# Shorter start-up and a rebalanced unit loop: first table split shared between engines, constants built differently, one evacuation chunk and the part sums moved

A Trainium2 kernel in raw Bass, reviewed for correctness before it was run.

## The reference

~~~python
import numpy as np
import jax
import jax.numpy as jnp
def _softmax(x, axis=-1):
    return jax.nn.softmax(x, axis=axis)
def _gelu(x):
    return jax.nn.gelu(x, approximate=True)
def _silu(x):
    return jax.nn.silu(x)
def _sigmoid(x):
    return jax.nn.sigmoid(x)
def _layernorm(x, axis=-1, eps=1e-05):
    m = jnp.mean(x, axis=axis, keepdims=True)
    v = jnp.var(x, axis=axis, keepdims=True)
    return (x - m) / jnp.sqrt(v + eps)
def _scatter_add(tgt, idx, src, axis=0):
    return tgt.at[idx].add(src)
def _segment_sum(src, seg, n):
    return jax.ops.segment_sum(src, seg, n)
kernel_name = 'mk_rec_standalone_d1_rec_r8_338394'
def setup_inputs(seed: int=0):
    np.random.seed(seed)
    _w = jnp.asarray
    def _rec_inputs():
        import jax
        import jax.numpy as jnp
        _rk = jax.random.key(seed)
        r_dense_features = -0.000520686 + 1.00062 * jax.random.normal(jax.random.fold_in(_rk, 1), (2048, 512), jnp.float32)
        r_sparse_features = jax.random.randint(jax.random.fold_in(_rk, 2), (26, 2048, 50), 0, 12500, jnp.int32)
        return (r_dense_features, r_sparse_features)
    r_dense_features, r_sparse_features = _rec_inputs()
    def _L0_rec_setup():
        import jax, jax.numpy as jnp
        import numpy as np
        NUM_TABLES = 26
        NUM_EMB = 12500
        EMB_DIM = 64
        DENSE_DIM = 512
        BATCH = 512
        BAG = 50
        HIDDEN_OUT = 512
        def _mlp(x, w1, b1, w2, b2):
            h = jax.nn.relu(x @ w1.T + b1)
            return jax.nn.relu(h @ w2.T + b2)
        key = jax.random.key(seed)
        ks = jax.random.split(key, 12)
        dense_features = jax.random.normal(ks[0], (BATCH, DENSE_DIM), dtype=jnp.float32)
        sparse_features = jax.random.randint(ks[1], (NUM_TABLES, BATCH, BAG), 0, NUM_EMB, dtype=jnp.int64)
        emb_tables = jax.random.normal(ks[2], (NUM_TABLES, NUM_EMB, EMB_DIM), dtype=jnp.float32) * 0.01
        d_w1 = jax.random.normal(ks[3], (DENSE_DIM, DENSE_DIM), dtype=jnp.float32) * (1.0 / np.sqrt(DENSE_DIM))
        d_b1 = jnp.zeros((DENSE_DIM,), dtype=jnp.float32)
        d_w2 = jax.random.normal(ks[4], (EMB_DIM, DENSE_DIM), dtype=jnp.float32) * (1.0 / np.sqrt(DENSE_DIM))
        d_b2 = jnp.zeros((EMB_DIM,), dtype=jnp.float32)
        feat_dim = EMB_DIM * NUM_TABLES + EMB_DIM
        o_w1 = jax.random.normal(ks[5], (HIDDEN_OUT, feat_dim), dtype=jnp.float32) * (1.0 / np.sqrt(feat_dim))
        o_b1 = jnp.zeros((HIDDEN_OUT,), dtype=jnp.float32)
        o_w2 = jax.random.normal(ks[6], (1, HIDDEN_OUT), dtype=jnp.float32) * (1.0 / np.sqrt(HIDDEN_OUT))
        o_b2 = jnp.zeros((1,), dtype=jnp.float32)
        return dict(dense_features=dense_features, sparse_features=sparse_features, emb_tables=emb_tables, d_w1=d_w1, d_b1=d_b1, d_w2=d_w2, d_b2=d_b2, o_w1=o_w1, o_b1=o_b1, o_w2=o_w2, o_b2=o_b2)
    _L0_rec_all = _L0_rec_setup()
    _L0_rec_in = {k: v for k, v in _L0_rec_all.items() if k in ('emb_tables', 'd_w1', 'd_b1', 'd_w2', 'd_b2', 'o_w1', 'o_b1', 'o_w2', 'o_b2')}
    del _L0_rec_all
    return {'r_dense_features': r_dense_features, 'r_sparse_features': r_sparse_features, 'L0_rec_emb_tables': _L0_rec_in['emb_tables'], 'L0_rec_d_w1': _L0_rec_in['d_w1'], 'L0_rec_d_b1': _L0_rec_in['d_b1'], 'L0_rec_d_w2': _L0_rec_in['d_w2'], 'L0_rec_d_b2': _L0_rec_in['d_b2'], 'L0_rec_o_w1': _L0_rec_in['o_w1'], 'L0_rec_o_b1': _L0_rec_in['o_b1'], 'L0_rec_o_w2': _L0_rec_in['o_w2'], 'L0_rec_o_b2': _L0_rec_in['o_b2']}
def reference(r_dense_features, r_sparse_features, L0_rec_emb_tables, L0_rec_d_w1, L0_rec_d_b1, L0_rec_d_w2, L0_rec_d_b2, L0_rec_o_w1, L0_rec_o_b1, L0_rec_o_w2, L0_rec_o_b2):
    import jax
    import jax.numpy as jnp
    def _L0_rec_ref(dense_features, sparse_features, emb_tables, d_w1, d_b1, d_w2, d_b2, o_w1, o_b1, o_w2, o_b2):
        import jax, jax.numpy as jnp
        import numpy as np
        NUM_TABLES = 26
        NUM_EMB = 12500
        EMB_DIM = 64
        DENSE_DIM = 512
        BATCH = 512
        BAG = 50
        HIDDEN_OUT = 512
        def _mlp(x, w1, b1, w2, b2):
            h = jax.nn.relu(x @ w1.T + b1)
            return jax.nn.relu(h @ w2.T + b2)
        dense_x = _mlp(dense_features, d_w1, d_b1, d_w2, d_b2)
        pooled = jax.vmap(lambda tbl, idx: jnp.take(tbl, idx, axis=0).sum(axis=1))(emb_tables, sparse_features)
        B = dense_features.shape[0]
        emb_x = jnp.transpose(pooled, (1, 0, 2)).reshape(B, -1)
        features = jnp.concatenate([dense_x, emb_x], axis=1)
        logits = _mlp(features, o_w1, o_b1, o_w2, o_b2)
        return logits
    y = _L0_rec_ref(r_dense_features, r_sparse_features, L0_rec_emb_tables, L0_rec_d_w1, L0_rec_d_b1, L0_rec_d_w2, L0_rec_d_b2, L0_rec_o_w1, L0_rec_o_b1, L0_rec_o_w2, L0_rec_o_b2)
    return y
_drawn_inputs = setup_inputs
def setup_inputs(seed=0):
    import zlib
    import numpy as np
    out = dict(_drawn_inputs(seed))
    spreads = {'L0_rec_d_b1': (0.0, 0.1), 'L0_rec_d_b2': (0.0, 0.1), 'L0_rec_o_b1': (0.0, 0.1)}
    factors = {}
    for name, (base, spread) in spreads.items():
        noise = np.random.default_rng([zlib.crc32(name.encode()), seed]).standard_normal(out[name].shape)
        drawn = base * np.exp(spread * noise) if base else spread * noise
        out[name] = jnp.asarray(drawn.astype(out[name].dtype))
    for name, factor in factors.items():
        out[name] = (out[name] * factor).astype(out[name].dtype)
    return out
~~~

## The kernel before

This version passed the check below.

~~~python
from contextlib import ExitStack
import concourse.bass as bass
from concourse import mybir
P = 128
ALU = mybir.AluOpType
ACT = mybir.ActivationFunctionType
AXX = mybir.AxisListType.X
F32 = mybir.dt.float32
BF16 = mybir.dt.bfloat16
U16 = mybir.dt.uint16
I32 = mybir.dt.int32
def build(nc, dense, sparse, tables, d_w1, d_b1, d_w2, d_b2, o_w1, o_b1, o_w2, o_b2, out):
    NT, NV, D = tables.shape
    _, NB, BAG = sparse.shape
    DI = dense.shape[1]
    HID = o_w1.shape[0]
    FEAT = o_w1.shape[1]
    assert NB % (2 * 8 * P) == 0 and NT % 2 == 0 and FEAT == D * (NT + 1) and 2 * D == P
    assert 2 * BAG <= P and HID == 512 and DI == 512
    LOW = -(-NV // P)
    TAIL = NV - (P - 1) * LOW
    UNITS = NB // P
    PAIRS = P // 2
    CHUNKS = 8
    CP = PAIRS // CHUNKS
    BLK = PAIRS // 4
    SLOTS = 3
    PARTS = 3 * D
    QK = NB // 2 // P
    HALF = 64
    BIAS_ROW = HALF + BAG
    K1 = BIAS_ROW + 2
    OFFSET = 0x4B00
    PAD = 1 << 14
    UT = NT * UNITS
    LOOPED = NT - 4
    DVE_CHUNKS = [7]
    ACT_CHUNKS = [c for c in range(CHUNKS) if c not in DVE_CHUNKS]
    NA, ND = len(ACT_CHUNKS), len(DVE_CHUNKS)
    scratch = nc.dram_tensor("pooled_scratch", [NB, NT * D], F32).ap()
    sparse_v = sparse.rearrange("t (k q s) j -> t q k (s j)", q=P, k=QK, s=2)
    with ExitStack() as ctx:
        def sb(name, shape, dt):
            return ctx.enter_context(nc.sbuf_tensor(name, shape, dt))
        def sem(name):
            return ctx.enter_context(nc.semaphore(name))
        parts = sb("parts", [P, 2, LOW, PARTS], BF16)
        rawbuf = sb("rawbuf", [P, 4 * FEAT], F32)
        raw = rawbuf[:, 0:LOW * D].rearrange("p (l d) -> p l d", d=D)
        counts = sb("counts", [P, 2, LOW, P], BF16)
        hot_high = sb("hot_high", [P, 2, BLK, P, 2], BF16)
        hot_low = sb("hot_low", [P, 2, BLK, LOW, 2], BF16)
        idx_raw = sb("idx_raw", [P, QK, 2, BAG], I32)
        idx_pad = sb("idx_pad", [P, QK, 2, HALF], U16)
        idx_t = sb("idx_t", [P, 2, QK * P], U16)
        high = sb("high", [P, 2, QK * P], U16)
        low = sb("low", [P, 2, QK * P], U16)
        iota_i = sb("iota_i", [P, P, 2], I32)
        iota = sb("iota", [P, P, 2], U16)
        ident_b = sb("ident_b", [P, P], BF16)
        ident_f = sb("ident_f", [P, P], F32)
        act_bias = sb("act_bias", [P, 1], F32)
        pooled = sb("pooled", [P, 2, D], F32)
        b1 = sb("b1", [P, 4], F32)
        b2 = sb("b2", [D, 1], F32)
        ob1 = sb("ob1", [P, 4], F32)
        ob2 = sb("ob2", [1, 1], F32)
        ow2 = sb("ow2", [P, 4], F32)
        y = sb("y", [1, 512], F32)
        slots = ctx.enter_context(nc.psum_tensor("slots", [P, SLOTS, 2, 512], F32))
        acc = [ctx.enter_context(nc.psum_tensor(f"acc{i}", [P, 512], F32)) for i in range(2)]
        idx_ps = slots[:, 2, 0, :].bitcast(BF16)
        consts_ready = sem("consts_ready")
        idx_loaded = sem("idx_loaded")
        idx_padded = sem("idx_padded")
        idx_transposed = sem("idx_transposed")
        idx_copied = sem("idx_copied")
        idx_split = sem("idx_split")
        table_loaded = sem("table_loaded")
        table_split = sem("table_split")
        ident_set = sem("ident_set")
        pool_turn = sem("pool_turn")
        raw_set = sem("raw_set")
        bias_set = sem("bias_set")
        digit_set = sem("digit_set")
        low_hot = sem("low_hot")
        hot_ready = sem("hot_ready")
        chunk_counted = sem("chunk_counted")
        act_evacuated = sem("act_evacuated")
        dve_evacuated = sem("dve_evacuated")
        unit_summed = sem("unit_summed")
        parts_added = sem("parts_added")
        stored = [sem(f"stored{i}") for i in range(2)]
        biases_loaded = sem("biases_loaded")
        w_loaded = sem("w_loaded")
        dw_loaded = sem("dw_loaded")
        nat_loaded = sem("nat_loaded")
        bank_transposed = sem("bank_transposed")
        act_copied = sem("act_copied")
        dve_copied = sem("dve_copied")
        product_ready = sem("product_ready")
        layer_out = sem("layer_out")
        y_stored = sem("y_stored")
        block = ctx.enter_context(nc.Block())
        flat = parts[:, :, :, :].rearrange("p a l c -> p (a l c)").bitcast(F32)
        NBLK = NT // 2 + 1
        o1 = 0
        ow1_t = flat[:, o1:o1 + NBLK * HID].rearrange("p (b o) -> p b o", b=NBLK)
        o1 += NBLK * HID
        dw1_t = flat[:, o1:o1 + 4 * DI].rearrange("p (b o) -> p b o", b=4)
        o1 += 4 * DI
        dw2_t = flat[:, o1:o1 + 4 * D].rearrange("p (b o) -> p b o", b=4)
        o1 += 4 * D
        feat_t = flat[:, o1:o1 + (NBLK - 1) * 512].rearrange("p (b n) -> p b n", n=512)
        o1 += (NBLK - 1) * 512
        assert o1 <= LOW * PARTS
        dense_hid = hot_high[:, :, :, :, :].rearrange("p a b c e -> p (a b c e)").bitcast(F32)
        hid = dense_hid[:, 4 * 512:8 * 512].rearrange("p (b n) -> p b n", n=512)
        dense_hid = dense_hid[:, 0:4 * 512].rearrange("p (b n) -> p b n", n=512)
        spare = hot_low[:, :, :, :, :].rearrange("p a b c e -> p (a b c e)").bitcast(F32)
        dense_out = spare[0:D, 0:512]
        dw2_n = spare[0:D, 512:1024]
        cflat = counts[:, :, :, :].rearrange("p a l c -> p (a l c)").bitcast(F32)
        feat_n = cflat[:, 0:4 * NT * D].rearrange("p (b f) -> p b f", b=4)
        x_n = cflat[:, 4 * NT * D:4 * NT * D + 4 * DI].rearrange("p (b f) -> p b f", b=4)
        x_t = cflat[:, 4 * NT * D + 4 * DI:4 * NT * D + 8 * DI].rearrange("p (b n) -> p b n", b=4)
        assert 4 * NT * D + 8 * DI <= LOW * P
        ow1_n = rawbuf[:, 0:4 * FEAT].rearrange("p (b f) -> p b f", b=4)
        dw1_n = feat_n[:, :, 0:DI]
        SUPERS = NB // 512
        SPLITS = 8
        CONSTS = 5 + 2 * 4
        W_BANKS = NBLK + 4 + 2
        X_BANKS = 4 + NBLK - 1
        def unit(tp, par, g2, k):
            return (2 * tp + par) * UNITS + 2 * g2 + k
        def last_user(c):
            return (0, c - SLOTS) if c >= SLOTS else (1, max(e for e in range(CHUNKS) if e % SLOTS == c))
        def chunk_src(c):
            return slots[:, c % SLOTS, :, :].rearrange("p b n -> p (b n)").bitcast(U16) \
                .rearrange("p (i l s) -> p l i s", i=CP, s=2)[:, 0:LOW, :, :]
        def chunk_dst(k, c):
            return counts[:, k, :, 2 * CP * c:2 * CP * (c + 1)].rearrange("p l (i s) -> p l i s", s=2)
        def mlp_bank(i):
            return slots[:, (i % 4) // 2, i % 2, :]
        def weight_copy(i):
            if i < NBLK:
                rows = D if i == 0 else P
                return mlp_bank(i)[0:rows, :], ow1_t[0:rows, i, :]
            if i < NBLK + 4:
                return mlp_bank(i), dw1_t[:, i - NBLK, :]
            j = 2 * (i - NBLK - 4)
            return mlp_bank(i)[:, 0:2 * D], dw2_t[:, j:j + 2, :].rearrange("p b o -> p (b o)")
        def input_dst(i):
            return x_t[:, i, :] if i < 4 else feat_t[:, i - 4, :]
        @block.sync
        def _(sp):
            def load_idx(t):
                sp.dma_start(idx_raw[:, :, :, :].rearrange("p k s j -> p k (s j)"), sparse_v[t]).then_inc(idx_loaded, 16)
            def load_table(t):
                for a, b in ((0, 112), (112, P - 1)):
                    sp.dma_start(raw[a:b, :, :], tables[t][a * LOW:b * LOW, :].rearrange("(p l) d -> p l d", l=LOW)) \
                      .then_inc(table_loaded, 16)
                sp.dma_start(raw[P - 1:P, 0:TAIL, :], tables[t][(P - 1) * LOW:NV, :].unsqueeze(0)).then_inc(table_loaded, 16)
            def store(t, u, row, k):
                sp.wait_ge(parts_added, u + 1)
                sp.dma_start(scratch[bass.ds(row, P), bass.ds(t * D, D)], pooled[:, k, :]).then_inc(stored[k], 16)
            def table(tp, par, idx=True, load=True):
                t = 2 * tp + par
                if load:
                    sp.wait_ge(table_split, SPLITS * (t + 1))
                    load_table(t + 1)
                if idx:
                    sp.wait_ge(idx_padded, t + 3)
                    load_idx(t + 3)
                with sp.Fori(0, UNITS // 2) as g2:
                    for k in range(2):
                        store(t, unit(tp, par, g2, k), (2 * g2 + k) * P, k)
            load_idx(0)
            sp.wait_ge(raw_set, 1)
            load_table(0)
            for t in (1, 2):
                sp.wait_ge(idx_padded, t)
                load_idx(t)
            sp.dma_start(b1[:, :], d_b1.rearrange("(b p) -> p b", p=P), allow_slow_non_contiguous=True).then_inc(biases_loaded, 16)
            sp.dma_start(b2[:, :], d_b2.rearrange("(p a) -> p a", a=1)).then_inc(biases_loaded, 16)
            sp.dma_start(ob1[:, :], o_b1.rearrange("(b p) -> p b", p=P), allow_slow_non_contiguous=True).then_inc(biases_loaded, 16)
            sp.dma_start(ob2[:, :], o_b2.rearrange("(p a) -> p a", a=1)).then_inc(biases_loaded, 16)
            sp.dma_start(ow2[:, :], o_w2.rearrange("a (b p) -> p (a b)", p=P), allow_slow_non_contiguous=True).then_inc(biases_loaded, 16)
            with sp.Fori(0, LOOPED // 2) as tp:
                table(tp, 0)
                table(tp, 1)
            for t in range(LOOPED, NT):
                if t == NT - 1:
                    sp.wait_ge(table_split, SPLITS * NT)
                    sp.dma_start(ow1_n[:, :, :], o_w1.rearrange("(b p) f -> p b f", p=P)).then_inc(w_loaded, 16)
                table(t // 2, t % 2, idx=t + 3 < NT, load=t + 1 < NT)
            sp.wait_ge(unit_summed, UT)
            sp.dma_start(dw1_n[:, :, :], d_w1.rearrange("(b p) f -> p b f", p=P)).then_inc(dw_loaded, 16)
            sp.dma_start(dw2_n[:, :], d_w2[:, :]).then_inc(dw_loaded, 16)
            sp.wait_ge(stored[0], 16 * UT // 2)
            sp.wait_ge(stored[1], 16 * UT // 2)
            def load_super(s):
                sp.dma_start(x_n[:, :, :], dense[bass.ds(s * 512, 512), :].rearrange("(b p) f -> p b f", p=P)).then_inc(nat_loaded, 16)
                sp.dma_start(feat_n[:, :, :], scratch[bass.ds(s * 512, 512), :].rearrange("(b p) f -> p b f", p=P)).then_inc(nat_loaded, 16)
            with sp.Fori(0, SUPERS) as s:
                sp.wait_ge(bank_transposed, W_BANKS + X_BANKS * s)
                load_super(s)
            sp.wait_ge(y_stored, 16 * SUPERS)
        @block.gpsimd
        def _(pool):
            n_const = 0
            def step(ins):
                nonlocal n_const
                n_const += 1
                ins.then_inc(consts_ready, 1)
                pool.wait_ge(consts_ready, n_const)
            def pad_idx(t):
                pool.wait_ge(idx_loaded, 16 * (t + 1))
                pool.sem_inc(pool_turn, 1)
                pool.tensor_copy(idx_pad[:, :, :, 0:BAG], idx_raw[:, :, :, :]).then_inc(idx_padded, 1)
            pool.memset(raw[96:P, TAIL:LOW, :], 0.0).then_inc(raw_set, 1)
            pool.wait_ge(raw_set, 1)
            step(pool.memset(idx_pad[:, :, :, :], PAD))
            pad_idx(0)
            step(pool.memset(ident_b[:, :], 0.0))
            step(pool.affine_select(out=ident_b[:, :], in_=ident_b[:, :], compare_op=ALU.not_equal, fill=1.0,
                                    base=0, pattern=[[-1, P]], channel_multiplier=1))
            step(pool.iota(iota_i[:, :, :], pattern=[[1, P], [0, 2]], base=0, channel_multiplier=0))
            step(pool.tensor_copy(iota[:, :, :], iota_i[:, :, :]))
            tail = slice(96, P)
            for b in range(2):
                step(pool.memset(hot_high[tail, b, :, :, :], 1.0))
                step(pool.memset(hot_low[tail, b, :, :, :], 0.0))
                for row, value in ((BIAS_ROW, float(1 << 23)), (BIAS_ROW + 1, float(OFFSET))):
                    rows = hot_low[tail, b, :, :, :].rearrange("p b l e -> p (b l e)")
                    step(pool.affine_select(out=rows, in_=rows, compare_op=ALU.not_equal, fill=value,
                                            base=96 - row, pattern=[[0, BLK * LOW * 2]], channel_multiplier=1))
            assert n_const == CONSTS
            pool.memset(ident_f[:, :], 0.0).then_inc(ident_set, 1)
            pool.wait_ge(ident_set, 1)
            pool.affine_select(out=ident_f[:, :], in_=ident_f[:, :], compare_op=ALU.not_equal, fill=1.0,
                               base=0, pattern=[[-1, P]], channel_multiplier=1).then_inc(ident_set, 1)
            pool.wait_ge(ident_set, 2)
            def split_table(t, par, t_static):
                pool.wait_ge(table_loaded, 48 * (t + 1))
                if not (t_static is not None and t_static < 2):
                    pool.wait_ge(unit_summed, UNITS * (t - 1))
                for n, rows in enumerate((slice(0, LOW // 2), slice(LOW // 2, LOW))):
                    x = raw[:, rows, :]
                    hi, mid, lo = (parts[:, par, rows, i * D:(i + 1) * D] for i in range(3))
                    at = SPLITS * t + 4 * n
                    pool.sem_inc(pool_turn, 1)
                    pool.tensor_copy(hi, x).then_inc(table_split, 1)
                    pool.wait_ge(table_split, at + 1)
                    pool.tensor_tensor(x, x, hi, ALU.subtract).then_inc(table_split, 1)
                    pool.wait_ge(table_split, at + 2)
                    pool.sem_inc(pool_turn, 1)
                    pool.tensor_copy(mid, x).then_inc(table_split, 1)
                    pool.wait_ge(table_split, at + 3)
                    pool.tensor_tensor(lo, x, mid, ALU.subtract).then_inc(table_split, 1)
                    pool.wait_ge(table_split, at + 4)
            for t in (1, 2):
                pool.wait_ge(idx_transposed, t)
                pad_idx(t)
            split_table(0, 0, 0)
            def table(tp, par, t_static=None, split=True, idx=True):
                t = 2 * tp + par
                if split:
                    split_table(t + 1, 1 - par, None if t_static is None else t_static + 1)
                if idx:
                    pool.wait_ge(idx_transposed, t + 3)
                    pad_idx(t + 3)
            table(0, 0, 0)
            table(0, 1, 1)
            with pool.Fori(1, LOOPED // 2) as tp:
                table(tp, 0)
                table(tp, 1)
            for t in range(LOOPED, NT):
                table(t // 2, t % 2, t, split=t + 1 < NT, idx=t + 3 < NT)
        @block.tensor
        def _(pe):
            def transpose_idx(t):
                pe.wait_ge(idx_padded, t + 1)
                if not isinstance(t, int) or t > 0:
                    pe.wait_ge(idx_copied, t)
                for k in range(QK):
                    last = pe.transpose(idx_ps[:, k * P:(k + 1) * P],
                                        idx_pad[:, k, :, :].rearrange("p s j -> p (s j)").bitcast(BF16), ident_b[:, :])
                last.then_inc(idx_transposed, 1)
            def count_chunk(v, c, first=False, copied=None):
                hf = c // (CHUNKS // 2)
                if c % (CHUNKS // 2) == 0:
                    pe.wait_ge(hot_ready, 2 * v + hf + 1)
                back, lc = last_user(c)
                if not (first and back):
                    who, n, at = (act_evacuated, NA, ACT_CHUNKS) if lc in ACT_CHUNKS else (dve_evacuated, ND, DVE_CHUNKS)
                    pe.wait_ge(who, n * (v - back) + at.index(lc) + 1)
                if c == 2 and copied is not None:
                    pe.wait_ge(idx_copied, copied)
                for i in range(CP):
                    r = CP * c + i - hf * (PAIRS // 2)
                    last = pe.matmul(slots[:, c % SLOTS, i // 4, (i % 4) * P:(i % 4) * P + LOW],
                                     hot_high[0:K1, hf, r // 2, :, r % 2], hot_low[0:K1, hf, r // 2, :, r % 2],
                                     start=True, stop=True)
                last.then_inc(chunk_counted, 1)
            def sum_steps(v, k, tpar, lo, hi):
                for l in range(lo, hi):
                    last = pe.matmul(acc[k][:, 0:PARTS], counts[:, k, l, :], parts[:, tpar, l, :],
                                     start=(l == 0), stop=(l == LOW - 1))
                if hi == LOW:
                    last.then_inc(unit_summed, 1)
            CUT = [0, 0, 14, 28, 42, 56, 70, 84, LOW]
            def iteration(u, k, tpar, t, copied, more=True):
                for c in range(CHUNKS):
                    if more:
                        count_chunk(u + 1, c, copied=copied)
                    if CUT[c] == 0 and CUT[c + 1] > 0:
                        pe.wait_ge(table_split, SPLITS * (t + 1))
                        pe.wait_ge(act_evacuated, NA * (u + 1))
                        pe.wait_ge(dve_evacuated, ND * (u + 1))
                    sum_steps(u, k, tpar, CUT[c], CUT[c + 1])
            def table(tp, par, idx=True, last=False):
                t = 2 * tp + par
                if idx:
                    pe.wait_ge(act_evacuated, NA * unit(tp, par, 0, 0) + ACT_CHUNKS.index(5) + 1)
                    transpose_idx(t + 2)
                copied = t + 3 if idx else None
                loop = UNITS // 2 - (1 if last else 0)
                with pe.Fori(0, loop) as g2:
                    for k in range(2):
                        iteration(unit(tp, par, g2, k), k, par, t, copied)
                if last:
                    iteration(UT - 2, 0, par, t, copied)
                    iteration(UT - 1, 1, par, t, copied, more=False)
            pe.wait_ge(consts_ready, CONSTS)
            transpose_idx(0)
            transpose_idx(1)
            for c in range(CHUNKS):
                count_chunk(0, c, first=True, copied=2)
            with pe.Fori(0, LOOPED // 2) as tp:
                table(tp, 0)
                table(tp, 1)
            for t in range(LOOPED, NT):
                table(t // 2, t % 2, idx=t + 2 < NT, last=t == NT - 1)
            def tbank(i):
                return slots[:, (i % 4) // 2, i % 2, :]
            def transposed(i, prior_act, prior_dve, blocks, rows):
                need = (i - 4) // 2 + 1 if i >= 4 else 0
                done, prior = (act_copied, prior_act) if i % 2 == 0 else (dve_copied, prior_dve)
                if not (isinstance(prior, int) and prior + need == 0):
                    pe.wait_ge(done, prior + need)
                for j, src in enumerate(blocks):
                    n = src.shape[0]
                    last = pe.transpose(tbank(i)[0:rows, j * n:(j + 1) * n], src, ident_f[0:n, 0:n])
                last.then_inc(bank_transposed, 1)
            pe.wait_ge(ident_set, 2)
            pe.wait_ge(w_loaded, 16)
            pe.wait_ge(parts_added, UT)
            n = 0
            for b in range(NBLK):
                cols = slice(0, D) if b == 0 else slice(D + P * (b - 1), D + P * b)
                transposed(n, 0, 0, [ow1_n[:, o, cols] for o in range(4)], D if b == 0 else P)
                n += 1
            pe.wait_ge(dw_loaded, 32)
            for b in range(4):
                transposed(n, 0, 0, [dw1_n[:, o, b * P:(b + 1) * P] for o in range(4)], P)
                n += 1
            for half in range(2):
                transposed(n, 0, 0, [dw2_n[:, (2 * half + j) * P:(2 * half + j + 1) * P] for j in range(2)], P)
                n += 1
            assert n == W_BANKS and W_BANKS % 2 == 0
            pe.wait_ge(biases_loaded, 80)
            out_bank = [slots[:, 2, 0, :], slots[:, 2, 1, :], acc[0][:, :], acc[1][:, :]]
            OUTS = 10
            with pe.Fori(0, SUPERS) as s:
                pe.wait_ge(nat_loaded, 32 * (s + 1))
                for i in range(X_BANKS):
                    src = [x_n[:, b, i * P:(i + 1) * P] for b in range(4)] if i < 4 else \
                          [feat_n[:, b, (i - 4) * P:(i - 3) * P] for b in range(4)]
                    transposed(i, W_BANKS // 2 + (X_BANKS + 1) // 2 * s, W_BANKS // 2 + X_BANKS // 2 * s, src, P)
                def product(m, terms, rows, after=None):
                    if m >= 4:
                        pe.wait_ge(layer_out, OUTS * s + m - 3)
                    for i, (w, x, wait) in enumerate(terms):
                        if wait is not None:
                            pe.wait_ge(layer_out, OUTS * s + wait)
                        last = pe.matmul(out_bank[m % 4][0:rows, :], w, x, start=(i == 0), stop=(i == len(terms) - 1))
                    last.then_inc(product_ready, 1)
                pe.wait_ge(act_copied, W_BANKS // 2 + (X_BANKS + 1) // 2 * (s + 1))
                pe.wait_ge(dve_copied, W_BANKS // 2 + X_BANKS // 2 * (s + 1))
                for o in range(4):
                    product(o, [(dw1_t[:, b, o * P:(o + 1) * P], x_t[:, b, :], None) for b in range(4)], P)
                product(4, [(dw2_t[:, b, :], dense_hid[:, b, :], b + 1) for b in range(4)], D)
                for o in range(4):
                    product(5 + o, [(ow1_t[:, b, o * P:(o + 1) * P], feat_t[:, b - 1, :], None) for b in range(1, NBLK)]
                            + [(ow1_t[0:D, 0, o * P:(o + 1) * P], dense_out, 5)], P)
                product(9, [(ow2[:, b:b + 1], hid[:, b, :], 6 + b) for b in range(4)], 1)
        @block.scalar
        def _(act):
            def copy_idx(t, tpar, ever=True):
                act.wait_ge(idx_transposed, t + 1)
                if ever:
                    act.wait_ge(idx_split, t - 1)
                act.activation(idx_t[:, tpar, :], idx_ps.bitcast(U16), ACT.Copy).then_inc(idx_copied, 1)
            def evacuate(v, k):
                for c in ACT_CHUNKS:
                    act.wait_ge(chunk_counted, CHUNKS * v + c + 1)
                    act.activation(chunk_dst(k, c), chunk_src(c), ACT.Identity, bias=act_bias[:, 0:1]).then_inc(act_evacuated, 1)
            def table(tp, par, idx=True, last=False):
                t = 2 * tp + par
                if idx:
                    copy_idx(t + 2, par)
                with act.Fori(0, UNITS // 2 - (1 if last else 0)) as g2:
                    evacuate(unit(tp, par, g2, 0) + 1, 1)
                    evacuate(unit(tp, par, g2, 1) + 1, 0)
                if last:
                    evacuate(UT - 1, 1)
            act.wait_ge(bias_set, 1)
            copy_idx(0, 0, ever=False)
            copy_idx(1, 1, ever=False)
            evacuate(0, 0)
            with act.Fori(0, LOOPED // 2) as tp:
                table(tp, 0)
                table(tp, 1)
            for t in range(LOOPED, NT):
                table(t // 2, t % 2, idx=t + 2 < NT, last=t == NT - 1)
            act.wait_ge(biases_loaded, 80)
            for i in range(0, W_BANKS, 2):
                act.wait_ge(bank_transposed, i + 1)
                src, dst = weight_copy(i)
                act.activation(dst, src, ACT.Copy).then_inc(act_copied, 1)
            with act.Fori(0, SUPERS) as s:
                for i in range(0, X_BANKS, 2):
                    act.wait_ge(bank_transposed, W_BANKS + X_BANKS * s + i + 1)
                    act.activation(input_dst(i), mlp_bank(i), ACT.Copy).then_inc(act_copied, 1)
                def layer(m, dst, bias, rows):
                    act.wait_ge(product_ready, 10 * s + m + 1)
                    banks = [slots[:, 2, 0, :], slots[:, 2, 1, :], acc[0][:, :], acc[1][:, :]]
                    act.activation(dst, banks[m % 4][0:rows, :], ACT.Relu, bias=bias).then_inc(layer_out, 1)
                for o in range(4):
                    layer(o, dense_hid[:, o, :], b1[:, o:o + 1], P)
                layer(4, dense_out, b2[:, 0:1], D)
                for o in range(4):
                    layer(5 + o, hid[:, o, :], ob1[:, o:o + 1], P)
                layer(9, y[:, :], ob2[:, 0:1], 1)
                act.wait_ge(layer_out, 10 * (s + 1))
                act.dma_start(out[bass.ds(s * 512, 512), :].rearrange("n a -> a n"), y[:, :]).then_inc(y_stored, 16)
                act.wait_ge(y_stored, 16 * (s + 1))
        @block.vector
        def _(dve):
            nset = [0]
            def split_idx(t, tpar):
                dve.wait_ge(idx_copied, t + 1)
                dve.tensor_scalar(high[:, tpar, :], idx_t[:, tpar, :], 1.0 / LOW, -(LOW - 1) / (2 * LOW),
                                  ALU.mult, ALU.add).then_inc(digit_set, 1)
                dve.wait_ge(digit_set, 2 * t + 1)
                dve.scalar_tensor_tensor(low[:, tpar, :], high[:, tpar, :], -float(LOW), idx_t[:, tpar, :],
                                         ALU.mult, ALU.add).then_inc(digit_set, 1)
                dve.wait_ge(digit_set, 2 * (t + 1))
                dve.sem_inc(idx_split, 1)
            def one_hots(n, v, hf, tpar, first, ever=True):
                if ever:
                    dve.wait_ge(chunk_counted, (CHUNKS // 2) * (n - 1))
                rows = slice(0, BIAS_ROW)
                def operands(size, part, dst):
                    a = iota[rows, 0:size, :].unsqueeze(1).to_broadcast([BIAS_ROW, BLK, size, 2])
                    b = part[rows, tpar, bass.ds(first, PAIRS // 2)].rearrange("p (b e) -> p b e", e=2) \
                        .unsqueeze(2).to_broadcast([BIAS_ROW, BLK, size, 2])
                    return dst[rows, hf, :, :, :], a, b
                dve.tensor_tensor(*operands(LOW, low, hot_low), ALU.is_equal).then_inc(low_hot, 1)
                dve.tensor_tensor(*operands(P, high, hot_high), ALU.is_equal)
                b_rows = hot_low[HALF:BIAS_ROW, hf, :, :, :].rearrange("p b l e -> p (b l e)")
                dve.wait_ge(low_hot, n + 1)
                dve.tensor_scalar(b_rows, b_rows, 65536.0, None, ALU.mult).then_inc(hot_ready, 1)
            def evacuate(v, k, c):
                if c not in DVE_CHUNKS:
                    return
                dve.wait_ge(chunk_counted, CHUNKS * v + c + 1)
                dve.tensor_scalar(chunk_dst(k, c), chunk_src(c), float(OFFSET), None, ALU.subtract).then_inc(dve_evacuated, 1)
            def add_parts(u, k, ever=True):
                dve.wait_ge(unit_summed, u + 1)
                if ever:
                    dve.wait_ge(stored[k], 8 * (u - k))
                dve.tensor_reduce(pooled[:, k, :], acc[k][:, 0:PARTS].rearrange("p (s d) -> p d s", s=3), AXX, ALU.add) \
                    .then_inc(parts_added, 1)
            def iteration(u, k, ones, ever=True):
                one_hots(2 * u + 3, u + 1, 1, *ones[0])
                evacuate(u + 1, 1 - k, 3)
                if ones[1] is not None:
                    one_hots(2 * u + 4, u + 2, 0, *ones[1])
                evacuate(u + 1, 1 - k, 7)
                add_parts(u, k, ever)
            def first_pair(g2, half, hf):
                return g2 * P + half * PAIRS + hf * (PAIRS // 2)
            def two_units(tp, par, g2, nxt, ever=True):
                iteration(unit(tp, par, g2, 0), 0, [(par, first_pair(g2, 1, 1)), (nxt[0], first_pair(nxt[1], 0, 0))], ever)
                iteration(unit(tp, par, g2, 1), 1, [(nxt[0], first_pair(nxt[1], 0, 1)), (nxt[0], first_pair(nxt[1], 1, 0))], ever)
            def table(tp, par, split=True, first=False, last=False):
                t = 2 * tp + par
                if split:
                    split_idx(t + 1, 1 - par)
                if first:
                    two_units(0, 0, 0, (0, 1), ever=False)
                with dve.Fori(int(first), UNITS // 2 - 1) as g2:
                    two_units(tp, par, g2, (par, g2 + 1))
                g2 = UNITS // 2 - 1
                if not last:
                    two_units(tp, par, g2, (1 - par, 0))
                else:
                    iteration(UT - 2, 0, [(par, first_pair(g2, 1, 1)), None])
                    add_parts(UT - 1, 1)
            dve.memset(act_bias[:, :], -float(OFFSET)).then_inc(bias_set, 1)
            dve.wait_ge(consts_ready, CONSTS)
            split_idx(0, 0)
            one_hots(0, 0, 0, 0, first_pair(0, 0, 0), ever=False)
            one_hots(1, 0, 1, 0, first_pair(0, 0, 1), ever=False)
            evacuate(0, 0, 3)
            one_hots(2, 1, 0, 0, first_pair(0, 1, 0))
            evacuate(0, 0, 7)
            table(0, 0, first=True)
            table(0, 1)
            with dve.Fori(1, LOOPED // 2) as tp:
                table(tp, 0)
                table(tp, 1)
            for t in range(LOOPED, NT):
                table(t // 2, t % 2, split=t + 1 < NT, last=t == NT - 1)
            for i in range(1, W_BANKS, 2):
                dve.wait_ge(bank_transposed, i + 1)
                src, dst = weight_copy(i)
                dve.tensor_copy(dst, src).then_inc(dve_copied, 1)
            with dve.Fori(0, SUPERS) as s:
                for i in range(1, X_BANKS, 2):
                    dve.wait_ge(bank_transposed, W_BANKS + X_BANKS * s + i + 1)
                    dve.tensor_copy(input_dst(i), mlp_bank(i)).then_inc(dve_copied, 1)
_INS = ['r_dense_features', 'r_sparse_features', 'L0_rec_emb_tables', 'L0_rec_d_w1', 'L0_rec_d_b1', 'L0_rec_d_w2',
        'L0_rec_d_b2', 'L0_rec_o_w1', 'L0_rec_o_b1', 'L0_rec_o_w2', 'L0_rec_o_b2']
def kernel(**inputs):
    import numpy as _np
    import concourse.bacc as _bacc
    from concourse import mybir as _mybir
    from concourse.bass_utils import run_bass_kernel_spmd as _run
    nc = _bacc.Bacc("TRN2", target_bir_lowering=False, num_devices=1)
    arrays, args = {}, []
    for name in _INS:
        a = _np.ascontiguousarray(inputs[name])
        arrays[f"in_{name}_dram"] = a
        args.append(nc.dram_tensor(f"in_{name}_dram", a.shape, _mybir.dt.from_np(a.dtype), kind="ExternalInput").ap())
    rows = inputs['r_dense_features'].shape[0]
    out = nc.dram_tensor("out_0_dram", (rows, 1), _mybir.dt.float32, kind="ExternalOutput").ap()
    build(nc, *args, out)
    r = _run(nc, [arrays], core_ids=[0])
    return r.results[0]["out_0_dram"]
~~~

## The change

The change shortens the time before the first unit and evens out the Vector engine's work inside the unit loop. Bias rows are built once in a small column and broadcast into `hot_low` by ScalarE. VectorE splits rows 0 to 71 of the first table while GpSimd splits the rest, and unit 0 is counted before the second index transpose. In the steady loop VectorE evacuates chunk 3 instead of chunk 7, and it sums the parts of unit u-1 in iteration u, just before that evacuation.

~~~diff
--- before.py
+++ after.py
@@ -33,9 +33,9 @@
     OFFSET = 0x4B00
     PAD = 1 << 14
     UT = NT * UNITS
     LOOPED = NT - 4
-    DVE_CHUNKS = [7]
+    DVE_CHUNKS = [3]
     ACT_CHUNKS = [c for c in range(CHUNKS) if c not in DVE_CHUNKS]
     NA, ND = len(ACT_CHUNKS), len(DVE_CHUNKS)
     scratch = nc.dram_tensor("pooled_scratch", [NB, NT * D], F32).ap()
     sparse_v = sparse.rearrange("t (k q s) j -> t q k (s j)", q=P, k=QK, s=2)
@@ -58,8 +58,9 @@
         iota_i = sb("iota_i", [P, P, 2], I32)
         iota = sb("iota", [P, P, 2], U16)
         ident_b = sb("ident_b", [P, P], BF16)
         ident_f = sb("ident_f", [P, P], F32)
+        bias_col = sb("bias_col", [P, 1], F32)
         act_bias = sb("act_bias", [P, 1], F32)
         pooled = sb("pooled", [P, 2, D], F32)
         b1 = sb("b1", [P, 4], F32)
         b2 = sb("b2", [D, 1], F32)
@@ -78,8 +79,10 @@
         idx_split = sem("idx_split")
         table_loaded = sem("table_loaded")
         table_split = sem("table_split")
         ident_set = sem("ident_set")
+        tails_set = sem("tails_set")
+        first_split = sem("first_split")
         pool_turn = sem("pool_turn")
         raw_set = sem("raw_set")
         bias_set = sem("bias_set")
         digit_set = sem("digit_set")
@@ -128,9 +131,11 @@
         ow1_n = rawbuf[:, 0:4 * FEAT].rearrange("p (b f) -> p b f", b=4)
         dw1_n = feat_n[:, :, 0:DI]
         SUPERS = NB // 512
         SPLITS = 8
-        CONSTS = 5 + 2 * 4
+        IDENT, BIASES, CONSTS = 3, 6, 9
+        TAIL_ROWS = slice(96, P)
+        FIRST = 72
         W_BANKS = NBLK + 4 + 2
         X_BANKS = 4 + NBLK - 1
         def unit(tp, par, g2, k):
             return (2 * tp + par) * UNITS + 2 * g2 + k
@@ -186,8 +191,9 @@
             sp.dma_start(b2[:, :], d_b2.rearrange("(p a) -> p a", a=1)).then_inc(biases_loaded, 16)
             sp.dma_start(ob1[:, :], o_b1.rearrange("(b p) -> p b", p=P), allow_slow_non_contiguous=True).then_inc(biases_loaded, 16)
             sp.dma_start(ob2[:, :], o_b2.rearrange("(p a) -> p a", a=1)).then_inc(biases_loaded, 16)
             sp.dma_start(ow2[:, :], o_w2.rearrange("a (b p) -> p (a b)", p=P), allow_slow_non_contiguous=True).then_inc(biases_loaded, 16)
+            sp.wait_ge(first_split, 4)
             with sp.Fori(0, LOOPED // 2) as tp:
                 table(tp, 0)
                 table(tp, 1)
             for t in range(LOOPED, NT):
@@ -218,36 +224,29 @@
             def pad_idx(t):
                 pool.wait_ge(idx_loaded, 16 * (t + 1))
                 pool.sem_inc(pool_turn, 1)
                 pool.tensor_copy(idx_pad[:, :, :, 0:BAG], idx_raw[:, :, :, :]).then_inc(idx_padded, 1)
-            pool.memset(raw[96:P, TAIL:LOW, :], 0.0).then_inc(raw_set, 1)
-            pool.wait_ge(raw_set, 1)
             step(pool.memset(idx_pad[:, :, :, :], PAD))
             pad_idx(0)
             step(pool.memset(ident_b[:, :], 0.0))
             step(pool.affine_select(out=ident_b[:, :], in_=ident_b[:, :], compare_op=ALU.not_equal, fill=1.0,
                                     base=0, pattern=[[-1, P]], channel_multiplier=1))
+            assert n_const == IDENT
+            step(pool.memset(bias_col[:, :], 0.0))
+            for row, value in ((BIAS_ROW, float(1 << 23)), (BIAS_ROW + 1, float(OFFSET))):
+                step(pool.affine_select(out=bias_col[:, :], in_=bias_col[:, :], compare_op=ALU.not_equal, fill=value,
+                                        base=-row, pattern=[[0, 1]], channel_multiplier=1))
+            assert n_const == BIASES
             step(pool.iota(iota_i[:, :, :], pattern=[[1, P], [0, 2]], base=0, channel_multiplier=0))
             step(pool.tensor_copy(iota[:, :, :], iota_i[:, :, :]))
-            tail = slice(96, P)
-            for b in range(2):
-                step(pool.memset(hot_high[tail, b, :, :, :], 1.0))
-                step(pool.memset(hot_low[tail, b, :, :, :], 0.0))
-                for row, value in ((BIAS_ROW, float(1 << 23)), (BIAS_ROW + 1, float(OFFSET))):
-                    rows = hot_low[tail, b, :, :, :].rearrange("p b l e -> p (b l e)")
-                    step(pool.affine_select(out=rows, in_=rows, compare_op=ALU.not_equal, fill=value,
-                                            base=96 - row, pattern=[[0, BLK * LOW * 2]], channel_multiplier=1))
+            step(pool.memset(hot_high[TAIL_ROWS, :, :, :, :], 1.0))
             assert n_const == CONSTS
-            pool.memset(ident_f[:, :], 0.0).then_inc(ident_set, 1)
-            pool.wait_ge(ident_set, 1)
-            pool.affine_select(out=ident_f[:, :], in_=ident_f[:, :], compare_op=ALU.not_equal, fill=1.0,
-                               base=0, pattern=[[-1, P]], channel_multiplier=1).then_inc(ident_set, 1)
-            pool.wait_ge(ident_set, 2)
-            def split_table(t, par, t_static):
+            def split_table(t, par, t_static, since=0):
                 pool.wait_ge(table_loaded, 48 * (t + 1))
                 if not (t_static is not None and t_static < 2):
                     pool.wait_ge(unit_summed, UNITS * (t - 1))
-                for n, rows in enumerate((slice(0, LOW // 2), slice(LOW // 2, LOW))):
+                middle = (since + LOW) // 2
+                for n, rows in enumerate((slice(since, middle), slice(middle, LOW))):
                     x = raw[:, rows, :]
                     hi, mid, lo = (parts[:, par, rows, i * D:(i + 1) * D] for i in range(3))
                     at = SPLITS * t + 4 * n
                     pool.sem_inc(pool_turn, 1)
@@ -262,9 +261,14 @@
                     pool.wait_ge(table_split, at + 4)
             for t in (1, 2):
                 pool.wait_ge(idx_transposed, t)
                 pad_idx(t)
-            split_table(0, 0, 0)
+            split_table(0, 0, 0, since=FIRST)
+            pool.memset(ident_f[:, :], 0.0).then_inc(ident_set, 1)
+            pool.wait_ge(ident_set, 1)
+            pool.affine_select(out=ident_f[:, :], in_=ident_f[:, :], compare_op=ALU.not_equal, fill=1.0,
+                               base=0, pattern=[[-1, P]], channel_multiplier=1).then_inc(ident_set, 1)
+            pool.wait_ge(ident_set, 2)
             def table(tp, par, t_static=None, split=True, idx=True):
                 t = 2 * tp + par
                 if split:
                     split_table(t + 1, 1 - par, None if t_static is None else t_static + 1)
@@ -332,13 +336,15 @@
                         iteration(unit(tp, par, g2, k), k, par, t, copied)
                 if last:
                     iteration(UT - 2, 0, par, t, copied)
                     iteration(UT - 1, 1, par, t, copied, more=False)
-            pe.wait_ge(consts_ready, CONSTS)
+            pe.wait_ge(consts_ready, IDENT)
             transpose_idx(0)
+            for c in range(CHUNKS):
+                count_chunk(0, c, first=True, copied=1)
+            pe.wait_ge(act_evacuated, ACT_CHUNKS.index(5) + 1)
             transpose_idx(1)
-            for c in range(CHUNKS):
-                count_chunk(0, c, first=True, copied=2)
+            pe.wait_ge(first_split, 4)
             with pe.Fori(0, LOOPED // 2) as tp:
                 table(tp, 0)
                 table(tp, 1)
             for t in range(LOOPED, NT):
@@ -415,12 +421,15 @@
                     evacuate(unit(tp, par, g2, 0) + 1, 1)
                     evacuate(unit(tp, par, g2, 1) + 1, 0)
                 if last:
                     evacuate(UT - 1, 1)
+            act.wait_ge(consts_ready, BIASES)
+            act.activation(hot_low[TAIL_ROWS, :, :, :, :].rearrange("p a b l e -> p (a b l e)"),
+                           bias_col[TAIL_ROWS, 0:1].to_broadcast([P - 96, 2 * BLK * LOW * 2]), ACT.Copy).then_inc(tails_set, 1)
             act.wait_ge(bias_set, 1)
             copy_idx(0, 0, ever=False)
+            evacuate(0, 0)
             copy_idx(1, 1, ever=False)
-            evacuate(0, 0)
             with act.Fori(0, LOOPED // 2) as tp:
                 table(tp, 0)
                 table(tp, 1)
             for t in range(LOOPED, NT):
@@ -483,42 +492,57 @@
                 if ever:
                     dve.wait_ge(stored[k], 8 * (u - k))
                 dve.tensor_reduce(pooled[:, k, :], acc[k][:, 0:PARTS].rearrange("p (s d) -> p d s", s=3), AXX, ALU.add) \
                     .then_inc(parts_added, 1)
-            def iteration(u, k, ones, ever=True):
+            def iteration(u, k, ones, add=True, ever=True):
                 one_hots(2 * u + 3, u + 1, 1, *ones[0])
+                if add:
+                    add_parts(u - 1, 1 - k, ever)
                 evacuate(u + 1, 1 - k, 3)
                 if ones[1] is not None:
                     one_hots(2 * u + 4, u + 2, 0, *ones[1])
-                evacuate(u + 1, 1 - k, 7)
-                add_parts(u, k, ever)
             def first_pair(g2, half, hf):
                 return g2 * P + half * PAIRS + hf * (PAIRS // 2)
-            def two_units(tp, par, g2, nxt, ever=True):
-                iteration(unit(tp, par, g2, 0), 0, [(par, first_pair(g2, 1, 1)), (nxt[0], first_pair(nxt[1], 0, 0))], ever)
-                iteration(unit(tp, par, g2, 1), 1, [(nxt[0], first_pair(nxt[1], 0, 1)), (nxt[0], first_pair(nxt[1], 1, 0))], ever)
+            def two_units(tp, par, g2, nxt, nth=None):
+                iteration(unit(tp, par, g2, 0), 0, [(par, first_pair(g2, 1, 1)), (nxt[0], first_pair(nxt[1], 0, 0))],
+                          add=nth != 0, ever=nth is None)
+                iteration(unit(tp, par, g2, 1), 1, [(nxt[0], first_pair(nxt[1], 0, 1)), (nxt[0], first_pair(nxt[1], 1, 0))],
+                          ever=nth != 0)
             def table(tp, par, split=True, first=False, last=False):
                 t = 2 * tp + par
                 if split:
                     split_idx(t + 1, 1 - par)
                 if first:
-                    two_units(0, 0, 0, (0, 1), ever=False)
-                with dve.Fori(int(first), UNITS // 2 - 1) as g2:
+                    two_units(0, 0, 0, (0, 1), nth=0)
+                    two_units(0, 0, 1, (0, 2), nth=1)
+                with dve.Fori(2 if first else 0, UNITS // 2 - 1) as g2:
                     two_units(tp, par, g2, (par, g2 + 1))
                 g2 = UNITS // 2 - 1
                 if not last:
                     two_units(tp, par, g2, (1 - par, 0))
                 else:
                     iteration(UT - 2, 0, [(par, first_pair(g2, 1, 1)), None])
+                    add_parts(UT - 2, 0)
                     add_parts(UT - 1, 1)
             dve.memset(act_bias[:, :], -float(OFFSET)).then_inc(bias_set, 1)
+            dve.memset(raw[TAIL_ROWS, TAIL:LOW, :], 0.0).then_inc(raw_set, 1)
+            split_idx(0, 0)
             dve.wait_ge(consts_ready, CONSTS)
-            split_idx(0, 0)
+            dve.wait_ge(tails_set, 1)
             one_hots(0, 0, 0, 0, first_pair(0, 0, 0), ever=False)
             one_hots(1, 0, 1, 0, first_pair(0, 0, 1), ever=False)
+            dve.wait_ge(table_loaded, 48)
+            x = raw[:, 0:FIRST, :]
+            hi, mid, lo = (parts[:, 0, 0:FIRST, i * D:(i + 1) * D] for i in range(3))
+            dve.tensor_copy(hi, x).then_inc(first_split, 1)
             evacuate(0, 0, 3)
+            dve.wait_ge(first_split, 1)
+            dve.tensor_tensor(x, x, hi, ALU.subtract).then_inc(first_split, 1)
+            dve.wait_ge(first_split, 2)
+            dve.tensor_copy(mid, x).then_inc(first_split, 1)
+            dve.wait_ge(first_split, 3)
+            dve.tensor_tensor(lo, x, mid, ALU.subtract).then_inc(first_split, 1)
             one_hots(2, 1, 0, 0, first_pair(0, 1, 0))
-            evacuate(0, 0, 7)
             table(0, 0, first=True)
             table(0, 1)
             with dve.Fori(1, LOOPED // 2) as tp:
                 table(tp, 0)
~~~

## The check

The check is the build for the chip, then a run in the instruction-level simulator with its race detector on. The run must end, and the outputs must be finite and agree with the reference within bounds. The ways it can end:

A. it passes
B. a data race: two accesses to the same memory (SBUF, PSUM or DRAM) that nothing orders, a PSUM bank conflict among them
C. a semaphore race: a wait that different increments can meet, or an increment or clear that is not ordered with a wait and can change what the wait sees
D. deadlock or hang: instructions wait on each other for ever, whether the build finds the cycle, the simulator stops, or the run times out
E. NaN or inf turns up in an output or on the way
F. wrong values: finite, but they differ from the reference by more than the check allows
G. a read of memory that was never written or still holds another tile's data, or an access out of bounds
H. the build refuses the kernel: no space, an operand or instruction that the hardware rules do not allow, or a check of the builder such as low-precision accumulation
I. the chip stops the program with an error

## The review, before the run

Sizes: LOW=98, TAIL=54, UNITS=16, UT=416, NA=7, ND=1, ACT_CHUNKS=[0,1,2,4,5,6,7].

**Accumulators after the move (most delicate).** `add_parts(u - 1, 1 - k, ever)` reads `acc[1-k]` in DVE iteration u. PE restarts that bank in iteration u+1, after `pe.wait_ge(dve_evacuated, ND * (u + 1))`, which there means u+2. That count comes from `evacuate(u + 1, 1 - k, 3)`, which follows the add in the DVE queue, so the read is ordered. The old code used the same in-order argument, both here and for the unsignalled `hot_high` write before `hot_ready`.

**Loop liveness.**
- DVE iteration u first needs `chunk_counted` 8(u+1), then `unit_summed` u. PE iteration u-1 supplies both.
- PE iteration u waits at c=4 for `hot_ready` 2u+4, from the first one-hot of DVE iteration u.
- At c=6 it waits for `dve_evacuated` u+2, which needs only chunk 3 counted and the earlier add.
- SP's last store of a table now waits for an add in the next DVE table. That add needs unit 16t counted and unit 16t-1 summed, both from PE table t-1, so no cycle forms.

**Slot reuse.** Chunk 6 reuses slot 0 after chunk 3 (DVE count v+1). Chunk 1 reuses slot 1 after chunk 7 (ACT count 7v). `last_user` and `.index` recompute both. DVE and ACT drain different slots at any time.

**Stored waits.** Adds 0 and 1 run with `ever=False`. Add 2 waits `stored[0]` for 16, and add 3 waits `stored[1]` for 16. Static pairs g2=0,1, then Fori 2..6, then g2=7 cover table 0. The tail adds 413, 414 and 415. One-hots run n=0..831 and DVE evacuations total 416.

**Start-up order.**
- PE transposes index 0, then counts unit 0 with `copied=1`. It waits `act_evacuated` 5 (chunk 5 out of slot 2) before `transpose_idx(1)` overwrites `idx_ps`.
- `transpose_idx(2)` waits `idx_copied` 2. ACT evacuates unit 0 before `copy_idx(1, 1, ever=False)`, matching PE.
- Chunk 6 of unit 0 needs DVE's chunk 3, which is behind `dve.wait_ge(table_loaded, 48)`. That load needs only `raw_set`, signalled earlier by DVE, so no cycle.
- `pad_idx(2)` needs transpose 1, and Pool's split follows it. PE needs that split only at c=1 of iteration 0.

**First split.** DVE owns rows 0:72, Pool 72:85 and 85:98, disjoint in `raw` and `parts`. Pool still makes 8 `table_split` increments. Each dependent DVE step waits for its predecessor on `first_split`. SP waits for 4 before reloading `raw`, and PE before reading `parts`. Pool's later overwrite of `parts[0]` follows `unit_summed` 16.

**Constants.** The steps count 3, 6, 9, matching the asserts.
- ACT reads `bias_col` after 6.
- DVE waits for 9 and `tails_set` before touching `hot_low` or `hot_high`. PE inherits that through `hot_ready`, so its own wait of 3 (`idx_pad`, `ident_b`) suffices.
- `base=-row` over all partitions hits rows 114 and 115. 2^23 and 19200 are exact in bf16. Rows 96..113 are overwritten by the one-hots.

**Raw tail.** DVE zeroes partitions 96..127, rows 54..97, before SP loads. Partition 127's tail stays zero through both splits. Pool's read is ordered through SP and the load.

**Build.** `bias_col` adds 4 bytes per partition to about 200 KiB, under the roughly 208 KiB that the Trainium skill's "SBUF — State Buffer" page calls usable. The `hot_high` memset has four contiguous free dims, within the 4-D operand layout given there. The ACT broadcast is [32, 6272] on both sides.

**Numerics.** Same subtract and round steps, on another fp32 engine.

Least trusted: the `acc` release, which rests solely on DVE order between the add and the chunk 3 evacuation; the waits close it.

A 0.87, B 0.04, C 0.01, D 0.03, E 0.005, F 0.015, G 0.01, H 0.015, I 0.005

Forecast: A

## The result

The version passed the check.

## Which parts matter

Each of these was run through the same check:

- the change without its part at lines 249 to 340 (from `for n, rows in enumerate((slice(0, LOW // 2), slice(LOW // 2, LOW))):`) of the kernel before: failed with a data race ("RaceCondition: Single-core race (core 0) / READ(rawbuf) without proper synchronization with prior op WRITE(rawbuf) which is Pool instruction #19, but this READ is only synchronized with Pool instructions through #15. / Prior Instruction I-441 :  PL TensorTensor wait:S[table_split]>=1 out=[dt.float32@rawbuf_set:[[6912, 128], [1, 3136]]] in=[dt.float32@rawbuf_set:[[6912, 128], [1, 3136]], dt.bfloat16@parts_set:[[37632, 128], [192, 49], [1, 64]]] op=AluOpType.subtract  update:S[table_split]++1")
- the change without its part at lines 492 to 520 (from `evacuate(u + 1, 1 - k, 7)`) of the kernel before: deadlocked ("DeadlockException: Deadlock detected! / simulate(): machine quiescent with 8 timeline(s) still parked — deadlock: /   core 0 I-4019: parked on SemWait { wait: SyncWait { sync_type: semaphore, id: 103, ant_name: Some("idx_transposed"), wait_mode: sem_ge_imm, wait_value: Some(2), wait_reg: None }, receive_overhead_ns: 8 }")

## Why

**DVE iteration and the acc banks.** Iteration u now runs `add_parts(u - 1, 1 - k, ever)`, which reads `acc[1-k]`, and then `evacuate(u + 1, 1 - k, 3)`. PE restarts that bank in iteration u+1, where `CUT` puts `pe.wait_ge(dve_evacuated, ND * (u + 1))` at c=1. With that unit number the wait asks for u+2, which is the increment of the evacuation queued behind the add. PE's `hot_ready` wait for 2u+5 at c=0 of that iteration also follows the add, since `one_hots(2 * u + 4, ...)` is queued behind it. Iteration UT-1 runs with `more=False` and has no such wait, so swapping those two DVE lines would let PE restart the bank during the reduce there (not run).

**No cycle in the loop.** In DVE iteration u, `one_hots(2 * u + 3, ...)` needs `chunk_counted` at 8(u+1) and the add needs `unit_summed` at u. PE iteration u-1 supplies both. PE iteration u then needs `hot_ready` 2u+4, which that first one-hot gives, and chunk 3 drained before chunk 6.

**Slots.** `DVE_CHUNKS = [3]` changes who drains chunks 3 and 7. The `lc in ACT_CHUNKS` test and `at.index(lc)` in `count_chunk` recompute the waits: chunk 6 waits on DVE, and chunk 1 waits on ACT for chunk 7. A hard-coded count from the old list would have been one off for chunks 4 to 6. This line was not run alone.

**First table shared by two engines.** DVE takes rows 0:72; Pool takes 72:85 and 85:98 through `since=FIRST`. The run without the part from `for n, rows in enumerate(...)` shows why they must be disjoint. Pool again split from row 0, and its in-place subtract wrote `[1, 3136]`, which is 49 rows of 64. The detector reported a read of `rawbuf` not ordered with that write. The printed message does not name the reader. By the code it is one of DVE's reads of `raw[:, 0:FIRST, :]`, because DVE waits for `table_loaded` but never for `table_split`.

That part also holds the new start-up order on PE. The old PE code waits `copied=2` at chunk 2, while ACT now runs `evacuate(0, 0)` before `copy_idx(1, 1, ever=False)`. On paper that is a deadlock, but the race came first, so this run does not show it.

**Reload and use of the first table.** `sp.wait_ge(first_split, 4)` stands before the loop that reloads `raw`, and `pe.wait_ge(first_split, 4)` before the loop that reads `parts`. Pool's eight `table_split` increments do not cover DVE's rows. Neither wait was removed alone.

**Start-up signals.** The run without the part from `evacuate(u + 1, 1 - k, 7)` deadlocked. That part includes DVE's `memset(raw[TAIL_ROWS, TAIL:LOW, :], 0.0).then_inc(raw_set, 1)`, and Pool's own memset had already gone. In code order:
- SP stops at `sp.wait_ge(raw_set, 1)`, after `load_idx(0)` and before `load_idx(1)`.
- Pool stops inside `pad_idx(1)`, for `idx_loaded` 32.
- PE, after unit 0, stops in `transpose_idx(1)`, for `idx_padded` 2.
- ACT, after `evacuate(0, 0)`, stops in `copy_idx(1, 1, ever=False)`, for `idx_transposed` 2, the wait the tool prints.

The holder is SP, waiting for an increment that no engine issues. The chain is read from the code; the tool prints one of its eight parked timelines.

**Not settled.** The deadlock came before the steady loop, so it says nothing of moving the add. Support for that part is the whole version's pass and the counts above. The `bias_col` broadcast was not left out in any run shown.

## On a chip

PE's release of `acc`, and of the `hot_high` rows written without an increment, takes a later Vector instruction's increment as proof that an earlier one is done. The Trainium skill's page "VectorE: DVE Perf Modes" says a Vector instruction that is not held can start before the previous one has finished, and nothing shown says whether their increments still complete in order on silicon. No chip run is shown.

## The review in hindsight

The forecast was right. The deciding step was tying the moved add to PE's wait: "That count comes from `evacuate(u + 1, 1 - k, 3)`, which follows the add in the DVE queue". It covers one place where the order inside the queue carries the safety; the unsignalled `hot_high` write is another. The review's "rests solely" is too strong: for every unit but the last, PE's `hot_ready` wait at c=0 also follows the add.

Two more of its checks meet the left-out parts. "DVE owns rows 0:72, Pool 72:85 and 85:98, disjoint in `raw` and `parts`" is the property whose loss gave the race. "That load needs only `raw_set`, signalled earlier by DVE, so no cycle" names the signal whose loss gave the deadlock.

It also saw that ACT's order of `evacuate(0, 0)` and the second index copy matches PE's, which no run isolates.

## What to carry to other kernels

When start-up work moves from one engine to another, check that the old owner's range shrinks to match and that every semaphore the old owner raised still has a producer. One run here raced because two engines covered the same rows of a buffer; the other deadlocked where `raw_set` had lost its only increment. When a chain of engines is parked, follow it back to a wait nobody signals or to a cycle, since the wait the tool prints may lie several engines downstream.
